# A change to a kernel

A Trainium2 kernel in raw Bass. Each change is traced through the code before it is run; then its result is given, and at the end why.

## The inputs

The reference program's inputs, by name, type and shape:

~~~text
x: float32 [64, 128, 256]
ctx_1024: float32 [64, 128, 256]
L0_attn_in_proj_w: float32 [1288, 256]
L0_attn_conv_w: float32 [768, 1, 4]
L0_attn_conv_b: float32 [768]
L0_attn_norm_w: float32 [512]
L0_attn_out_proj_w: float32 [256, 512]
L0_attn_dt_bias: float32 [8]
L0_attn_A_log: float32 [8]
L0_attn_D_param: float32 [8]
L0_xattn_Wq: float32 [256, 256]
L0_xattn_bq: float32 [256]
L0_xattn_Wk: float32 [256, 256]
L0_xattn_bk: float32 [256]
L0_xattn_Wv: float32 [256, 256]
L0_xattn_bv: float32 [256]
L0_xattn_Wo: float32 [256, 256]
L0_xattn_bo: float32 [256]
L0_ffn_wf: float32 [256, 256]
L0_ffn_uf: float32 [256, 256]
L0_ffn_bf: float32 [256]
L0_ffn_wi: float32 [256, 256]
L0_ffn_ui: float32 [256, 256]
L0_ffn_bi: float32 [256]
L0_ffn_wc: float32 [256, 256]
L0_ffn_uc: float32 [256, 256]
L0_ffn_bc: float32 [256]
L0_ffn_wo: float32 [256, 256]
L0_ffn_uo: float32 [256, 256]
L0_ffn_bo: float32 [256]
L0_ffn_in_c: float32 [256]
L1_attn_w_q: float32 [256, 256]
L1_attn_w_k: float32 [256, 64]
L1_attn_w_v: float32 [256, 64]
L1_attn_w_o: float32 [256, 256]
L1_attn_g: float32 [256]
L1_xattn_Wq: float32 [256, 256]
L1_xattn_bq: float32 [256]
L1_xattn_Wk: float32 [256, 256]
L1_xattn_bk: float32 [256]
L1_xattn_Wv: float32 [256, 256]
L1_xattn_bv: float32 [256]
L1_ffn_gate_w: float32 [8, 256]
L1_ffn_lb_bias: float32 [8]
L1_ffn_expert_gate_w: float32 [8, 128, 256]
L1_ffn_expert_up_w: float32 [8, 128, 256]
L1_ffn_expert_down_w: float32 [8, 256, 128]
L1_ffn_shared_gate_w: float32 [256, 256]
L1_ffn_shared_up_w: float32 [256, 256]
L1_ffn_shared_down_w: float32 [256, 256]
~~~

## The kernel

This version passes the check below. Parts that the changes do not touch are left out, as marked.

~~~python
from contextlib import ExitStack, contextmanager
import numpy as np
import concourse.bass as bass
from concourse import mybir
P = 128
D = 256
DI = 512
NH = 8
HD = 64
CONV = 4
XBC = DI + 2 * P
HEADS = 16
DH = 16
KV = 4
E = 8
# ... lines 16 to 20 left out
I32 = mybir.dt.int32
ALU = mybir.AluOpType
ACT = mybir.ActivationFunctionType
AX = mybir.AxisListType
ds = bass.ds
C_ID, C_UP, C_COS, C_SIN, C_RF, C_EVEN, C_ODD, C_IOTA, C_ONE, C_3_2, C_EVEN1, C_ODD1, C_END = (
    0, 128, 256, 272, 288, 304, 305, 306, 314, 442, 443, 444, 445)
TOKENS = 64 * P
PAIRS = E * (E - 1) // 2
SLOTS = (TOKENS + PAIRS * (P - 1)) // P
R_UP, R_SLOT, R_PAIR, R_STEP, R_TOK, R_END = np.cumsum([C_END, P, 1, PAIRS, 2 * PAIRS, TOKENS // P]).tolist()
ROW = 2 * D + 4
def constant_table():
# ... lines 34 to 47 left out
    t[:, C_IOTA:C_IOTA + E] = E - np.arange(E)
    t[:, C_ONE:C_ONE + P] = 1.0
# ... lines 50 to 52 left out
    t[:, R_PAIR:R_PAIR + PAIRS] = np.arange(PAIRS)
    pairs = np.array([(E - 1 - j, E - 1 - i) for j in range(E) for i in range(j)])
    t[:, R_STEP:R_STEP + 2 * (PAIRS - 1)] = (D * np.diff(pairs, axis=0)).T.reshape(-1)
    t[:, R_TOK:R_TOK + TOKENS // P] = np.arange(P)[:, None] + P * np.arange(TOKENS // P)[None, :]
    return t
SIGNALS = {
# ... lines 59 to 64 left out
    """.split(),
# ... lines 66 to 75 left out
    """.split(),
    "layer1": """
        s_shift s_guess s_n1 s_n2 s_n3 s_n4 s_n5 s_n6 s_n7 s_n8 s_n9 s_n10 s_n11
        d_shift d_guess d_n1 d_n2 d_n3 d_n4 d_n5 d_n6 d_n7 d_n8 d_n9 d_n10 d_n11
        g_shift g_guess g_n1 g_n2 g_n3 g_n4 g_n5 g_n6 g_n7 g_n8 g_n9 g_n10 g_n11
        w2_load0 w2_load1 w2_load2 w2_load3 w2_tr w2_hi w2_lo
        b_v b_vrow l1_bias s_xo s_u s_h s_x3 s_stats s_aggr s_seed s_rs s_xn s_tr s_hi s_lo s_qkv s_qr s_v s_qtr s_kT
        s_qT s_sc s_max s_exp s_ptr s_pt s_ptv s_pv s_rec s_rinv s_rtr s_rT s_o s_ohi s_olo s_proj s_x4
        d_stats d_aggr d_seed d_rs d_xn d_ctx d_x4b d_tr d_xcT d_qk d_vmm d_qk_sb d_v d_sc d_max
# ... lines 85 to 94 stand in the diff
        sp_passed pool_passed k_hlo k_acc k_y k_put0 k_put1 k_put2 k_put3 k_put4 k_put5 k_put6 k_put7
    """.split(),
}
def decoder(nc, args, xo_dram, cum_dram, table, out):
    (x, ctx, in_proj, conv_w, conv_b, norm_w, out_proj, dt_bias, A_log, D_param,
     c_Wq, c_bq, c_Wk, c_bk, c_Wv, c_bv, c_Wo, c_bo,
# ... lines 101 to 103 left out
    NB = x.shape[0]
    NT = NB * E
    with ExitStack() as stack:
        def sb(name, shape, dt=F32):
            return stack.enter_context(nc.sbuf_tensor(name, shape, dt))
        S = {name: stack.enter_context(nc.semaphore(name))
             for name in ["const_loaded", "p_stored", "t_table"] + [f"x_loaded{c}" for c in range(8)]}
        @contextmanager
        def phase(name):
            own = {n: nc.alloc_semaphore(name=n) for n in SIGNALS[name]}
            S.update(own)
            with nc.Block() as block_:
                yield block_
            nc.clear_and_free_semaphores(list(own.values()))
            nc.all_engine_barrier()
        bank = [stack.enter_context(nc.psum_tensor(f"bank{k}", [P, 512], F32)) for k in range(8)]
# ... lines 120 to 154 left out
        const = sb("const", [P, C_END])
        ident = const[:, C_ID:C_ID + P]
# ... lines 157 to 167 left out
        work = sb("work", [P, WORK])
# ... lines 169 to 219 left out
        def weights(pre, scratch, jobs):
# ... lines 221 to 226 left out
            def tensor(e, js=None):
                for j in js or range(len(jobs)):
                    _, n, _, _, sc = jobs[j]
# ... lines 230 to 239 left out
            def scalar(e, js=None):
                for j in js or range(len(jobs)):
                    _, n, dst, f, _ = jobs[j]
# ... lines 243 to 247 left out
            def scale(e, js):
# ... lines 249 to 252 left out
            def vector(e, js=None):
                for j in js or range(len(jobs)):
                    _, n, dst, f, _ = jobs[j]
# ... lines 256 to 260 left out
                    else:
                        e.scalar_tensor_tensor(out=place(1), in0=src, scalar=f, in1=place(0).bitcast(F32),
                                               op0=ALU.mult, op1=ALU.subtract).then_inc(S[pre + "_lo"], 1)
# ... lines 264 to 310 left out
        NQ = D + 2 * KV * DH
        w_s = sb("w_s", [P, 4 * NQ + 4 * D], F32R)
# ... lines 313 to 375 left out
        with phase("start") as block:
            @block.sync
            def _(e):
                e.dma_start(const[:, :], table[:, 0:C_END]).then_inc(S["const_loaded"], 16)
                e.dma_start(dt_stage, in_proj[DI + XBC:DI + XBC + NH, :]).then_inc(S["dt_loaded"], 16)
                w0[0](e, range(LATE[0]))
                for dst, src in ((qkv_raw[:, :, 0:D], s_wq.rearrange("(k p) n -> p k n", p=P)),
                                 (qkv_raw[:, :, D:D + KV * DH], s_wk.rearrange("(k p) n -> p k n", p=P)),
                                 (qkv_raw[:, :, D + KV * DH:NQ], s_wv.rearrange("(k p) n -> p k n", p=P)),
                                 (so_raw, s_wo.rearrange("(k p) n -> p k n", p=P)),
                                 (gcol, s_g.rearrange("(j p) -> p j", p=P)),
                                 (dbq, d_bq.rearrange("(j p) -> p j", p=P)),
                                 (dbk, d_bk.rearrange("(j p) -> p j", p=P)),
                                 (lbb, lb_bias.partition_broadcast(P)),
                                 (gate_stage, gate_w)):
                    with nc.allow_non_contiguous_dma(reason="small vectors, once"):
                        e.dma_start(dst, src).then_inc(S["l1_small"], 16)
                w0[0](e, LATE)
                e.wait_ge(S["p_kept"], 1)
                e.dma_start(cum_dram.rearrange("(k c) (h t) -> (c h) k t", k=NT // P, h=NH),
                            cumT.rearrange("p (k t) -> p k t", t=P)).then_inc(S["p_stored"], 16)
            @block.gpsimd
            def _(e):
                for c in range(NB // CHUNK):
                    e.dma_start(x_res[:, c * CHUNK * D:(c + 1) * CHUNK * D].rearrange("p (b d) -> p b d", d=D),
                                x[c * CHUNK:(c + 1) * CHUNK].rearrange("b t d -> t b d")).then_inc(S[f"x_loaded{c}"], 16)
                for dst, src in ((cw, conv_w.rearrange("(j p) o k -> p j (o k)", p=P)),
                                 (cb, conv_b.rearrange("(j p) -> p j", p=P)),
                                 (expA, A_log.partition_broadcast(P)), (dtb, dt_bias.partition_broadcast(P)),
                                 (dpar, D_param.partition_broadcast(P)),
                                 (gb[:, 0:2], bf.rearrange("(j p) -> p j", p=P)),
                                 (gb[:, 2:4], bi.rearrange("(j p) -> p j", p=P)),
                                 (gb[:, 4:6], bc.rearrange("(j p) -> p j", p=P)),
                                 (inc, in_c.rearrange("(j p) -> p j", p=P)),
                                 (bvc, c_bv.rearrange("(j p) -> p j", p=P)),
                                 (bqk_row[:, 0:D], c_bq.partition_broadcast(P)),
                                 (bqk_row[:, D:2 * D], c_bk.partition_broadcast(P)),
                                 (bo2_in, c_bo.partition_broadcast(P)), (bo_row, bo.partition_broadcast(P)),
                                 (nw_row, norm_w.partition_broadcast(P))):
                    with nc.allow_non_contiguous_dma(reason="small vectors, once"):
                        e.dma_start(dst, src).then_inc(S["small_loaded"], 16)
            @block.tensor
            def _(e):
# ... lines 419 to 474 left out
            def _(e):
                def take(p):
                    e.wait_ge(S["q_tr"], p + 1)
                    if past(p - 3): e.wait_ge(S["q_dt"], p - 3)
                    e.activation(q_x[p % 4].rearrange("p t c i -> p (t c i)"), x_bank[p % 2][:, :], ACT.Copy)\
                        .then_inc(S["q_xT"], 1)
                for p in range(PAIRS_OF_X):
                    take(p)
                    w0[2](e, jobs_of(p))
                e.wait_ge(S["q_dt"], PAIRS_OF_X)
                e.activation(q_dtT, dt_bank[:, :], ACT.Copy).then_inc(S["q_held"], 1)
                e.wait_ge(S["small_loaded"], 15 * 16)
                e.activation(expA, expA, ACT.Exp).then_inc(S["expA_ready"], 1)
                e.wait_ge(S["p_min"], 1)
                e.activation(pdt[1], pdt[1], ACT.Exp).then_inc(S["p_chain"], 1)
                e.wait_ge(S["p_chain"], 1)
                e.activation(pdt[3], pdt[1], ACT.Ln, bias=const[:, C_ONE:C_ONE + 1]).then_inc(S["p_act"], 1)
                w0[2](e, LATE)
                e.wait_ge(S["q_gate"], 1)
                e.activation(w_gate[:, :, :], small_bank[:, 2 * NH:2 * NH + 2 * E].rearrange("p (k n) -> p k n", k=2),
                             ACT.Copy).then_inc(S["b_gate"], 1)
                e.wait_ge(S["l1_wg"], 1)
                e.activation(w_sqkv[:, 0], qkv_raw, ACT.Copy).then_inc(S["l1_whi"], 1)
                e.activation(w_so[:, 0], so_raw, ACT.Copy).then_inc(S["l1_whi"], 1)
                e.wait_ge(S["p_cumT"], 1)
                e.activation(cumT, bank[6][:, :], ACT.Copy).then_inc(S["p_kept"], 1)
            @block.vector
            def _(e):
                n = 0
                def link(i):
                    nonlocal n
                    n += 1
                    i.then_inc(S["p_stats"], 1)
                    e.wait_ge(S["p_stats"], n)
# ... lines 509 to 553 left out
                e.tensor_scalar(nw_row, nw_row, float(np.sqrt(DI)), None, ALU.mult).then_inc(S["halved"], 1)
                e.tensor_copy(bvr[:, 0, :], bvc).then_inc(S["bv_hi"], 1)
                e.wait_ge(S["bv_hi"], 1)
                e.tensor_tensor(bvr[:, 1, :], bvc, bvr[:, 0, :].bitcast(F32), ALU.subtract).then_inc(S["bv_lo"], 1)
                e.wait_ge(S["halved"], 2)
                e.tensor_copy(d_state[:, :, :], inc.unsqueeze(2).to_broadcast([P, 2, P])).then_inc(S["start_state"], 1)
# ... lines 560 to 576 left out
                e.tensor_tensor(w_so[:, 1], so_raw, w_so[:, 0].bitcast(F32), ALU.subtract).then_inc(S["l1_wlo"], 1)
# ... lines 578 to 618 left out
        def attention_stage(pre, qT, kT, vx, kv_of, Pb, PT, rT, sc_banks, pt_banks, o_bank, o_free):
# ... lines 620 to 645 left out
            def maximum(e, b, g):
                e.wait_ge(S[pre + "_sc"], 4 * b + g + 1)
                e.tensor_reduce(a_nm[:, 4 * g:4 * g + 4], sc_banks[g % 2][:, :].rearrange("p (h k) -> p h k", k=P),
                                AX.X, ALU.max, negate=True).then_inc(S[pre + "_max"], 1)
# ... lines 650 to 659 left out
            def inverse(e, b):
                e.wait_ge(S[pre + "_exp"], 4 * b + 4)
                if past(b): e.wait_ge(S[pre + "_rtr"], b)
                e.reciprocal(a_ri, a_sum).then_inc(S[pre + "_rec"], 1)
                e.wait_ge(S[pre + "_rec"], b + 1)
                e.tensor_copy(a_wide.rearrange("p (h d) -> p h d", d=DH),
                              a_ri.unsqueeze(2).to_broadcast([P, HEADS, DH])).then_inc(S[pre + "_rinv"], 1)
# ... lines 667 to 675 left out
            def take(e, b, g):
                e.wait_ge(S[pre + "_ptr"], 4 * b + g + 1)
                if past(b): e.wait_ge(S[pre + "_pv"], b)
                e.activation(PT[:, 512 * g:512 * g + 512], pt_bank[:, :], ACT.Copy).then_inc(S[pre + "_pt"], 1)
# ... lines 680 to 689 left out
            def take_inverse(e, b):
                e.wait_ge(S[pre + "_rtr"], b + 1)
                if past(b): e.wait_ge(S[pre + "_o"], b)
                e.activation(rT, pt_bank[:, 0:D], ACT.Copy).then_inc(S[pre + "_rT"], 1)
# ... lines 694 to 715 left out
        with phase("layer0") as block:
            @block.sync
            def _(e):
# ... lines 719 to 756 left out
            def _(e):
# ... lines 758 to 916 left out
            def _(e):
                def hi(pre, b, dst, src, *free):
# ... lines 919 to 921 left out
                    e.activation(dst, src, ACT.Copy).then_inc(S[pre + "_hi"], 1)
                def take_T(ready, b, dst, src, done, *free):
# ... lines 924 to 926 left out
                    e.activation(dst, src, ACT.Copy).then_inc(S[done], 1)
# ... lines 928 to 942 left out
                def m_gate(b):
                    e.wait_ge(S["m_z"], b + 1)
                    if past(b): e.wait_ge(S["m_y2"], b)
                    e.activation(m_zg_, bank[2][:, :], ACT.Tanh, scale=0.5).then_inc(S["m_ztanh"], 1)
# ... lines 947 to 949 left out
                def m_tokens(b):
# ... lines 951 to 953 left out
                    e.activation(m_xt_, bank[1][:, :], ACT.Copy).then_inc(S["m_xt"], 1)
                def m_exp(b, half):
                    e.wait_ge(S["m_rel"], 2 * b + 1 + half)
                    e.activation(m_E[:, 4 * half:4 * half + 4, :], m_E[:, 4 * half:4 * half + 4, :], ACT.Exp,
                                 scale=-1.0).then_inc(S["m_exp"], 1)
# ... lines 959 to 973 left out
                def c_heads(b):
# ... lines 975 to 978 left out
                    for odd, mask in enumerate(c_masks):
                        e.activation(c_qT[:, odd], bank[3][:, 0:D].rearrange("p (k t) -> p k t", k=2),
                                     ACT.Copy, scale=mask).then_inc(S["c_qT"], 1)
# ... lines 982 to 992 left out
                def r_candidate(b):
# ... lines 994 to 998 left out
                    e.activation(r_xo_[:, :], bank[7][:, D:2 * D], ACT.Copy).then_inc(S["r_xo"], 1)
# ... lines 1000 to 1062 left out
            def _(e):
                def lo(pre, b, dst, src, high):
                    e.wait_ge(S[pre + "hi"], b + 1)
                    e.tensor_tensor(dst, src, high.bitcast(F32), ALU.subtract).then_inc(S[pre + "lo"], 1)
                def apply_norm(pre, b, dst, src, mean, rstd):
                    e.tensor_scalar(dst, src, mean, rstd, ALU.subtract, ALU.mult).then_inc(S[pre + "_xn"], 1)
# ... lines 1069 to 1106 left out
                def m_weights(b, half):
                    e.wait_ge(S["m_exp"], 2 * b + 1 + half)
                    part = m_E[:, 4 * half:4 * half + 4, :]
# ... lines 1110 to 1121 left out
                def m_root(b):
                    e.wait_ge(S["m_ss"], b + 1)
                    e.tensor_scalar(m_ss_, m_ss_, float(4 * DI * EPS), None, ALU.add).then_inc(S["m_seed"], 1)
                    if past(b): e.wait_ge(S["m_x1"], b)
                    rsqrt_seed(e, "m", b, m_ss_, m_xh_, m_t_, m_r_)
                def m_ylow(b):
                    e.wait_ge(S["m_yhi"], b + 1)
                    e.tensor_tensor(m_yT[:, 1], bank[1][:, :].rearrange("p (k t) -> p k t", t=P),
                                    m_yT[:, 0].bitcast(F32), ALU.subtract).then_inc(S["m_ylo"], 1)
# ... lines 1131 to 1251 left out
            def _(e):
# ... lines 1253 to 1257 left out
                def scale_tokens(b):
# ... lines 1259 to 1262 left out
                    e.tensor_tensor(m_xdt_.rearrange("p (h d) -> p h d", d=HD), x3,
                                    c_dt.unsqueeze(2).to_broadcast([P, NH, HD]), ALU.mult).then_inc(S["m_xdt"], 1)
                    e.wait_ge(S["m_xdt"], b + 1)
                    e.tensor_tensor(m_xD.rearrange("p (h d) -> p h d", d=HD), x3,
                                    dpar.unsqueeze(2).to_broadcast([P, NH, HD]), ALU.mult).then_inc(S["m_xd"], 1)
                def rotate(b):
# ... lines 1269 to 1271 left out
                    e.tensor_tensor(c_rot_.rearrange("p (h o d) -> p h o d", o=2, d=DH // 2),
                                    c_qk.rearrange("p (h o d) -> p h o d", o=2, d=DH // 2)[:, :, ::-1, :],
                                    const[:, C_SIN:C_SIN + DH].rearrange("p (o d) -> p o d", o=2).unsqueeze(1)
                                    .to_broadcast([P, 2 * HEADS, 2, DH // 2]), ALU.mult).then_inc(S["c_rot"], 1)
# ... lines 1276 to 1330 left out
        att1 = attention_stage("s", s_qT_, s_kT_.unsqueeze(1).to_broadcast([P, 2, P]), s_vx, lambda h: h % KV,
                               s_P, s_PT, s_rT_, [bank[2], bank[3]], [bank[4], bank[7]], bank[1], "s_x4")
        spare = [wk(D) for _ in range(2)] + [work[:, WORK - 4 * NB - D:WORK - 4 * NB], rows[:, 2 * D:3 * D]]
# ... lines 1334 to 1340 left out
        wide = []
        for x_ in range(E + 2):
            up_down = (rows_of(e_gate[x_], 0), rows_of(e_up[x_], 0)) if x_ < E else (rows_of(sh_gate, x_ - E), rows_of(sh_up, x_ - E))
            wide.append((*up_down, [w_gu[:, s, :, x_ * D:x_ * D + D].rearrange("p k (o r) -> p o k r", o=2) for s in range(2)]))
        for x_ in range(0, E, 2):
            wide.append((whole(e_down[x_]), whole(e_down[x_ + 1]),
                         [w[:, x_:x_ + 2, :].rearrange("p x (c d) -> p x c d", c=2) for w in w_dnp]))
        wide.append((rows_of(sh_down, 0), rows_of(sh_down, 1),
                     [w[:, E:E + 2, :].rearrange("p x (o d) -> p o x d", o=2) for w in w_dnp]))
        rpos_, wpos[0], rpos[0] = rpos[0], 0, 0
        def by_tile(a):
            return a.rearrange("p (b e) -> p b e", e=E)
        def by_pair(a):
            return a.rearrange("p (b q) -> p b q", q=PAIRS)
        t_prod = by_pair(wk(NB * PAIRS))
        r_hot = by_pair(w_s[:, 0:NB * PAIRS])
# ... lines 1357 to 1362 stand in the diff
        t_max, t_max2, t_key, t_key2, t_upper, t_lower, t_square, t_id, t_rcp = (wk(NB) for _ in range(9))
        t_table = wk(R_END - C_END)
        r_up, r_slot, r_pair, r_tok = (t_table[:, a - C_END:a - C_END + n] for a, n in
                                       ((R_UP, P), (R_SLOT, 1), (R_PAIR, PAIRS), (R_TOK, TOKENS // P)))
        r_step = [t_table[:, a - C_END:a - C_END + PAIRS - 1] for a in (R_STEP, R_STEP + PAIRS - 1)]
        HALF = 16
        t_tiles, t_ends = wk(PAIRS), [wk(PAIRS + HALF) for _ in range(6)]
        t_start, t_whole = wk(PAIRS), wk(PAIRS).bitcast(I32)
        t_gone, t_step = wk(PAIRS), wk(2 * PAIRS).rearrange("p (c q) -> p c q", c=2)
        t_owner = wk(2)
        t_place = wk(NB)
        t_sums, t_mean = wk(2 * E), wk(2 * E)
# ... lines 1375 to 1377 left out
        where = wk(4 * NB).rearrange("p (b f) -> p b f", f=4)
        owner = rows[0:1, 0:2 * SLOTS].bitcast(I32)
        logits = tab3[:, :, 0:E]
        rpos[0] = rpos_
        EARLY = NB - 4
        def choose(e, lo, hi, t_sig, hot, link):
            def at(a):
                return a[:, lo:hi]
            def wide(a):
                return at(a).unsqueeze(2).to_broadcast([P, hi - lo, E])
            def across(a):
                return a.unsqueeze(1).to_broadcast([P, hi - lo, E])
            def first_of_max(s_, max_, key_, first_):
                link(e.tensor_reduce(at(max_), at(s_), AX.X, ALU.max))
                link(e.tensor_tensor(at(t_tmp), at(s_), wide(max_), ALU.is_equal))
                link(e.tensor_tensor(at(t_tmp), at(t_tmp), across(const[:, C_IOTA:C_IOTA + E]), ALU.mult))
                link(e.tensor_reduce(at(key_), at(t_tmp), AX.X, ALU.max))
                link(e.tensor_tensor(at(first_), at(t_tmp), wide(key_), ALU.is_equal))
            e.wait_ge(S[t_sig], 1)
            link(e.tensor_scalar(at(t_s), at(t_s), 1.0, None, ALU.add))
            link(e.reciprocal(at(t_s), at(t_s)))
            yield
            first_of_max(t_s, t_max, t_key, t_first)
# ... lines 1401 to 1411 left out
            e.wait_ge(S["t_table"], 16)
            e.tensor_tensor(at(r_hot), at(t_id).unsqueeze(2).to_broadcast([P, hi - lo, PAIRS]),
                            r_pair.unsqueeze(1).to_broadcast([P, hi - lo, PAIRS]), ALU.is_equal).then_inc(S[hot], 1)
            yield
        with phase("layer1") as block:
            @block.sync
            def _(e):
                e.dma_start(dbv_row, d_bv.partition_broadcast(P)).then_inc(S["l1_bias"], 16)
                def load_output(b):
                    if past(b): e.wait_ge(S["s_u"], b)
                    e.dma_start(s_xo_, tile(xo_dram, b)).then_inc(S["s_xo"], 16)
                def load_context(b):
                    if past(b): e.wait_ge(S["d_tr"], b)
                    e.dma_start(d_ctx_, tile(ctx, b)).then_inc(S["d_ctx"], 16)
                def step(i):
                    b = i
                    if live(b):
                        load_output(b)
                    b = i - 2
                    if live(b):
                        load_context(b)
                def expert_weights():
                    for j, (*pair, _) in enumerate(wide):
                        if j >= 4: e.wait_ge(S["w2_tr"], j - 3)
                        for half, src in zip(halves[j % 4], pair):
                            e.dma_start(half, src).then_inc(S[f"w2_load{j % 4}"], 16)
                pipeline(e, 2, step, 0, expert_weights)
                e.wait_ge(S["s_proj"], NB)
                e.dma_start(t_table, table[:, C_END:R_END]).then_inc(S["t_table"], 16)
            @block.tensor
            def _(e):
# ... lines 1443 to 1450 left out
                e.wait_ge(S["w2_lo"], len(wide))
# ... lines 1452 to 1492 left out
                def d_turn(b):
                    e.wait_ge(S["d_exp"], b + 1)
                    e.transpose(bank[6][:, 0:P], d_P_, ident).then_inc(S["d_ptr"], 1)
# ... lines 1496 to 1571 left out
            def _(e):
                def copy(ready, count, dst, src, done, free=None):
                    if past(count): e.wait_ge(S[ready], count)
                    if free and past(free[1]): e.wait_ge(S[free[0]], free[1])
                    e.activation(dst, src, ACT.Copy).then_inc(S[done], 1)
# ... lines 1577 to 1581 left out
                def s_values(b):
                    e.wait_ge(S["s_qr"], 2 * b + 2)
                    if past(b): e.wait_ge(S["s_pv"], b)
                    e.activation(s_vx.rearrange("p (h d) -> p h d", d=VX)[:, :, 0:DH], bank[0][:, D + KV * DH:NQ].rearrange("p (h d) -> p h d", d=DH),
                                 ACT.Copy).then_inc(S["s_v"], 1)
                def s_heads(b):
                    e.wait_ge(S["s_qtr"], b + 1)
                    if past(4 * b): e.wait_ge(S["s_sc"], 4 * b)
                    e.activation(s_kT_, bank[0][:, D:D + P], ACT.Copy).then_inc(S["s_kT"], 1)
                    for odd, mask in enumerate(s_masks):
                        e.activation(s_qT_[:, odd], blocks(0, 2), ACT.Copy, scale=mask).then_inc(S["s_qT"], 1)
# ... lines 1593 to 1659 left out
                def early_scores(i):
                    if i == NB + 2:
                        e.wait_ge(S["s_proj"], NB)
                        e.wait_ge(S["g_lg"], EARLY)
                        e.activation(t_s[:, 0:EARLY], logits[:, 0:EARLY], ACT.Exp, scale=-1.0).then_inc(S["t_early"], 1)
                pipeline(e, 6, step, 0, expert_weights, early_scores)
            @block.vector
            def _(e):
                def lo(pre, b, dst, src, high):
                    e.wait_ge(S[pre + "hi"], b + 1)
                    e.tensor_tensor(dst, src, high.bitcast(F32), ALU.subtract).then_inc(S[pre + "lo"], 1)
# ... lines 1671 to 1687 left out
                def s_rotary(b):
# ... lines 1689 to 1691 left out
                    e.tensor_tensor(s_qr_[:, 0:D].rearrange("p (h d) -> p h d", d=DH),
                                    bank[0][:, 0:D].rearrange("p (h d) -> p h d", d=DH),
                                    rf.unsqueeze(1).to_broadcast([P, HEADS, DH]), ALU.mult).then_inc(S["s_qr"], 1)
# ... lines 1695 to 1705 left out
                def d_maximum(b):
                    e.wait_ge(S["d_sc"], b + 1)
                    if past(b): e.wait_ge(S["d_nmax"], b)
                    e.tensor_reduce(d_mx, bank[6][:, 0:P], AX.X, ALU.max).then_inc(S["d_max"], 1)
                    e.wait_ge(S["d_max"], b + 1)
                    if past(b): e.wait_ge(S["d_exp"], b)
                    e.tensor_scalar(d_nm, d_mx, -1.0 / float(np.sqrt(D)), None, ALU.mult).then_inc(S["d_nmax"], 1)
                def d_residual(b):
                    e.wait_ge(S["d_exp"], b + 1)
                    if past(b): e.wait_ge(S["d_x5"], b)
                    e.reciprocal(d_ri, d_sum).then_inc(S["d_rinv"], 1)
# ... lines 1717 to 1727 left out
                def g_logits(b):
                    e.wait_ge(S["g_sum"], b + 1)
                    e.tensor_tensor(tab[:, ds(b * TAB, E)], bank[5][:, D:D + E], lbb, ALU.add).then_inc(S["g_lg"], 1)
# ... lines 1731 to 1791 left out
                def expert_weights():
                    for j, (_, _, dst) in enumerate(wide):
                        e.wait_ge(S["w2_hi"], j + 1)
                        e.tensor_tensor(dst[1], bank[1 + j % 4][:, :].rearrange("p (o c r) -> p o c r", o=2, c=2),
                                        dst[0].bitcast(F32), ALU.subtract).then_inc(S["w2_lo"], 1)
                links = 0
                def link(i):
                    nonlocal links
                    links += 1
                    i.then_inc(S["t_link"], 1)
                    e.wait_ge(S["t_link"], links)
                early = choose(e, 0, EARLY, "t_early", "t_hot0", link)
# ... lines 1804 to 1807 left out
            @block.gpsimd
            def _(e):
                e.wait_ge(S["l1_bias"], 16)
                def newton(pre, b, cols):
                    rsqrt_newton(e, pre, b, cols[3], cols[4], cols[5])
                def add_bias(b):
                    e.wait_ge(S["d_xn"], b + 1)
                    e.tensor_tensor(x_res[:, ds(b * D, D)], x_res[:, ds(b * D, D)], dbv_row, ALU.add).then_inc(S["d_x4b"], 1)
                def step(i):
                    b = i - 13
                    if live(b):
                        newton("g", b, g_cols)
                    b = i - 11
                    if live(b):
                        newton("d", b, d_cols)
                        add_bias(b)
                    b = i - 8
                    if live(b):
# ... lines 1826 to 1930 stand in the diff
        f_T = [wr(2 * D).rearrange("p (s k t) -> p s k t", s=2, k=2) for _ in range(2)]
        f_hT = [wr(2 * D).rearrange("p (s k t) -> p s k t", s=2, k=2) for _ in range(2)]
        f_t = [wk(2 * P).rearrange("p (x i) -> p x i", x=2) for _ in range(2)]
        f_h_ = [wk(2 * P).rearrange("p (x i) -> p x i", x=2) for _ in range(2)]
        k_y_ = wk(8 * D).rearrange("p (r d) -> p r d", r=8)
        w_dn2 = [w.rearrange("p j d -> p (j d)") for w in w_dnp]
# ... lines 1937 to 1961 left out
        with phase("experts") as block:
            @block.sync
            def _(e):
                for r in range(RF):
                    e.wait_ge(S[f"f_put{r}"], 16 * (NB // RF))
                def load(i, r, turn):
                    if used(i, RK):
                        e.wait_ge(S[f"k_put{r}"], 16 * turn)
                        e.sem_inc(S["sp_passed"], 1)
                    src = slots.rearrange("(s p) d -> s p d", p=P)
                    src = src[i] if isinstance(i, int) else src[ds(i, 1)].rearrange("o p d -> p (o d)")
                    e.dma_start(k_row[:, r, :], src).then_inc(S[f"k_row{r}"], 16)
                rounds(e, SLOTS, RK, LK, lambda stage: stage(0, load))
                for r in range(RK):
# ... lines 1976 to 1981 stand in the diff
                    if used(i, 2): e.wait_ge(S["f_lo"], i - 1)
                    for c in range(2):
                        last = e.transpose(bank[6 + q][:, c * P:c * P + P], f_row[:, r, c * P:c * P + P], ident)
                    last.then_inc(S["f_tr"], 1)
                def up(i, r, turn):
                    q = r % 2
# ... lines 1988 to 1990 left out
                def turned(i, r, turn):
# ... lines 1992 to 1994 left out
                    for j in range(2):
                        last = e.transpose(bank[2 + q][:, j * P:j * P + P], f_h_[q][:, j, :], ident)
                    last.then_inc(S["f_htr"], 1)
                def down(i, r, turn):
# ... lines 1999 to 2001 left out
                    for j in range(2):
                        last = mm3(e, bank[4 + q][:, 0:D], (f_hT[q][:, 0, j, :], f_hT[q][:, 1, j, :]),
                                   (w_dnp[0][:, E + j, :], w_dnp[1][:, E + j, :]), j == 0, j == 1)
# ... lines 2005 to 2012 left out
                def k_transpose(i, r, turn):
# ... lines 2014 to 2016 left out
                    for c in range(2):
                        last = e.transpose(bank[6 + q][:, c * P:c * P + P], k_row[:, r, c * P:c * P + P], ident)
                    last.then_inc(S["k_tr"], 1)
                column = {}
                def columns(h, k):
# ... lines 2022 to 2026 left out
                    got = nc.values_load_multi_w_load_instructions(
                        owner[0:1, ds(2 * a, n)], engines=[mybir.EngineType.PE], min_val=0, max_val=(E - 1) * D,
                        skip_runtime_bounds_check_because="an expert's number times D")[1]
                    skip = 0 if not isinstance(h, int) else a - first
                    for m, value in enumerate(got):
# ... lines 2032 to 2042 left out
                def k_turned(i, r, turn):
# ... lines 2044 to 2046 left out
                    for x_ in range(2):
                        last = e.transpose(bank[2 + q][:, x_ * P:x_ * P + P], f_h_[q][:, x_, :], ident)
# ... lines 2049 to 2056 left out
                                   (w_dn2[0][:, of], w_dn2[1][:, of]), x_ == 0, x_ == 1)
                    last.then_inc(S["k_acc"], 1)
                def slot(stage):
                    stage(3, k_transpose)
                    stage(4, k_up)
                    stage(5, k_turned)
                    stage(6, k_down)
# ... lines 2064 to 2069 stand in the diff
                    if used(i, 2): e.wait_ge(S["f_gu"], i - 1)
                    e.activation(f_T[q][:, 0], bank[6 + q][:, 0:D].rearrange("p (k t) -> p k t", k=2), ACT.Copy)\
                        .then_inc(S["f_hi"], 1)
                def gate(i, r, turn):
                    q = r % 2
                    e.wait_ge(S["f_gu"], i + 1)
                    if used(i, 2): e.wait_ge(S["f_h"], i - 1)
                    e.activation(f_t[q], bank[q][:, :].rearrange("p (x o i) -> p x o i", x=2, o=2)[:, :, 0, :],
                                 ACT.Tanh, scale=0.5).then_inc(S["f_tanh"], 1)
                def hidden(i, r, turn):
# ... lines 2080 to 2082 left out
                    e.activation(f_hT[q][:, 0], bank[2 + q][:, 0:2 * P].rearrange("p (k t) -> p k t", k=2), ACT.Copy)\
# ... lines 2084 to 2089 left out
                def k_high(i, r, turn):
# ... lines 2091 to 2093 left out
                    e.activation(f_T[q][:, 0], bank[6 + q][:, 0:D].rearrange("p (k t) -> p k t", k=2), ACT.Copy)\
                        .then_inc(S["k_hi"], 1)
                def k_gate(i, r, turn):
# ... lines 2097 to 2099 left out
                    e.activation(f_t[q], bank[q][:, :].rearrange("p (x o i) -> p x o i", x=2, o=2)[:, :, 0, :],
                                 ACT.Tanh, scale=0.5).then_inc(S["k_tanh"], 1)
                def k_hidden(i, r, turn):
# ... lines 2103 to 2105 left out
                    e.activation(f_hT[q][:, 0], bank[2 + q][:, 0:2 * P].rearrange("p (k t) -> p k t", k=2), ACT.Copy)\
                        .then_inc(S["k_hhi"], 1)
                def slot(stage):
                    stage(3, k_high)
                    stage(4, k_gate)
                    stage(5, k_hidden)
# ... lines 2112 to 2117 stand in the diff
                    e.tensor_scalar(f_row[:, r, 0:D], x_res[:, ds(i * D, D)], tab[:, ds(i * TAB + 3 * NH, 1)],
                                    tab[:, ds(i * TAB + 3 * NH + 1, 1)], ALU.subtract, ALU.mult)
                    src = where[:, i] if isinstance(i, int) else where[:, ds(i, 1)].rearrange("p o f -> p (o f)")
                    e.tensor_copy(f_row[:, r, 2 * D:ROW].bitcast(I32), src.bitcast(I32)).then_inc(S["f_xn"], 1)
                def low(i, r, turn):
                    q = r % 2
                    e.wait_ge(S["f_hi"], i + 1)
                    e.tensor_tensor(f_T[q][:, 1], bank[6 + q][:, 0:D].rearrange("p (k t) -> p k t", k=2),
                                    f_T[q][:, 0].bitcast(F32), ALU.subtract).then_inc(S["f_lo"], 1)
# ... lines 2127 to 2136 left out
                def hidden(i, r, turn):
                    q = r % 2
                    e.wait_ge(S["f_hhi"], i + 1)
                    e.tensor_tensor(f_hT[q][:, 1], bank[2 + q][:, 0:2 * P].rearrange("p (k t) -> p k t", k=2),
                                    f_hT[q][:, 0].bitcast(F32), ALU.subtract).then_inc(S["f_hlo"], 1)
# ... lines 2142 to 2152 left out
                def k_low(i, r, turn):
                    q = r % 2
                    e.wait_ge(S["k_hi"], i + 1)
                    e.tensor_tensor(f_T[q][:, 1], bank[6 + q][:, 0:D].rearrange("p (k t) -> p k t", k=2),
                                    f_T[q][:, 0].bitcast(F32), ALU.subtract).then_inc(S["k_lo"], 1)
# ... lines 2158 to 2170 left out
                def k_hidden(i, r, turn):
                    q = r % 2
                    e.wait_ge(S["k_hhi"], i + 1)
                    e.tensor_tensor(f_hT[q][:, 1], bank[2 + q][:, 0:2 * P].rearrange("p (k t) -> p k t", k=2),
                                    f_hT[q][:, 0].bitcast(F32), ALU.subtract).then_inc(S["k_hlo"], 1)
# ... lines 2176 to 2187 left out
            def _(e):
                last_slot, last_token = e.to_reg(SLOTS * P - 1), e.to_reg(TOKENS - 1)
                def scatter(i, r, turn):
                    e.wait_ge(S["f_x6"], i + 1)
                    e.sem_inc(S["pool_passed"], 1)
                    e.indirect_dma_start(slots, bass.IndirectOffsetOnAxis(f_row[:, r, 2 * D + 3:ROW].bitcast(I32), 0),
                                         f_row[:, r, :], None, bounds_check=last_slot).then_inc(S[f"f_put{r}"], 16)
                rounds(e, NB, RF, LF, lambda stage: stage(5, scatter))
                def spread(i, r, turn):
                    e.wait_ge(S["k_y"], i + 1)
                    e.sem_inc(S["pool_passed"], 1)
                    e.indirect_dma_start(tokens_out,
                                         bass.IndirectOffsetOnAxis(k_row[:, r, 2 * D + 2:2 * D + 3].bitcast(I32), 0),
                                         k_y_[:, r, :], None, bounds_check=last_token, oob_is_err=False).then_inc(S[f"k_put{r}"], 16)
                rounds(e, SLOTS, RK, LK, lambda stage: stage(7, spread))
# ... lines 2203 to 2231 left out
~~~

## The check

Each version is built for the chip and then run in the instruction-level simulator with its race detector on. The run must end, and the outputs must be finite and agree with the reference within bounds. A version can fail by a data race, a semaphore race, a deadlock, NaN or inf, wrong values, a read of memory that it has not written, or a refusal by the build. The simulator fills memory that was never written with NaN and refuses most reads of bytes that still belong to an earlier tile.

## Change 1, to the kernel above

~~~diff
--- before.py
+++ after.py
@@ -85,10 +85,8 @@
         d_nmax d_exp d_ptr d_pt d_pv d_rinv d_x5 g_stats g_aggr g_seed g_rs g_xn g_tr g_xnT g_lg
         g_sum t_early t_link t_hot0
     """.split(),
-    "route": """
-        t_chain t_sig t_hot t_tiles t_prefix t_whole t_rank t_sums t_tot t_owner t_ownT t_ones
-    """.split(),
     "experts": """
+        t_chain t_sig t_hot t_tiles t_prefix t_whole t_begin t_rank t_sums t_tot t_owner t_ownT t_ones
         f_xn f_tr f_hi f_lo f_gu f_tanh f_tg f_h f_htr f_hhi f_hlo f_acc f_x6
         f_put0 f_put1 f_put2 f_put3 f_put4 f_put5 f_put6 f_put7
         k_row0 k_row1 k_row2 k_row3 k_row4 k_row5 k_row6 k_row7 k_tr k_hi k_lo k_gu k_tanh k_tg k_h k_htr k_hhi
@@ -1357,6 +1355,7 @@
         t_hot = r_hot.bitcast(F32)
         at_ = NB * PAIRS
         r_one, r_below, r_tiles = w_s[:, at_:at_ + P], w_s[:, at_ + P:at_ + 2 * P], w_s[:, at_ + 2 * P:at_ + 2 * P + PAIRS]
+        r_start, r_tile = w_s[0:1, at_ + 2 * P + PAIRS:at_ + 2 * P + 2 * PAIRS], w_s[:, at_ + 2 * P + 2 * PAIRS:at_ + 3 * P + 2 * PAIRS]
         r_before = by_pair(wr(NB * PAIRS))
         t_s, t_first, t_second = (by_tile(wk(NT)) for _ in range(3))
         t_mask, t_tmp = by_tile(rows[:, 2 * D:4 * D]), by_tile(r_tfi_[:, :, :].rearrange("p a b -> p (a b)"))
@@ -1826,105 +1825,104 @@
                         newton("s", b, s_cols)
                 pipeline(e, 13, step)
         SPARE = 16 * PAIRS
-        with phase("route") as block:
-            @block.tensor
-            def _(e):
-                e.wait_ge(S["t_ones"], 1)
-                e.wait_ge(S["t_hot"], 1)
-                for q in range(PAIRS):
-                    last = e.matmul(bank[7][0:NB, SPARE + 2 * q:SPARE + 2 * q + 2], r_hot[:, :, q], r_one[:, 0:2],
-                                    start=True, stop=True)
-                last.then_inc(S["t_tiles"], 1)
-                e.wait_ge(S["t_prefix"], 1)
-                e.matmul(bank[4][:, SPARE:SPARE + PAIRS], r_one[0:NB], r_tiles[0:NB], start=True, stop=True)\
-                    .then_inc(S["t_whole"], 1)
-                for g in range(4):
-                    e.matmul(bank[g][:, 0:SPARE], r_below, r_hot[:, 16 * g:16 * g + 16, :], start=True, stop=False)
-                    e.matmul(bank[g][:, 0:SPARE], r_one[0:NB], r_before[0:NB, 16 * g:16 * g + 16, :],
-                             start=False, stop=True).then_inc(S["t_rank"], 1)
-                e.wait_ge(S["t_sums"], 1)
-                e.matmul(bank[5][:, SPARE:SPARE + 2 * E], const[:, C_ONE:C_ONE + P], t_sums, start=True, stop=True)\
-                    .then_inc(S["t_tot"], 1)
-                e.wait_ge(S["t_owner"], 1)
-                for c in range(2):
-                    last = e.transpose(bank[6][0:1, c * P:c * P + SLOTS], t_owner[0:SLOTS, c:c + 1], ident[0:SLOTS, 0:SLOTS])
-                last.then_inc(S["t_ownT"], 1)
-            @block.scalar
-            def _(e):
-                e.activation(t_s[:, EARLY:], logits[:, EARLY:], ACT.Exp, scale=-1.0).then_inc(S["t_sig"], 1)
-                e.activation(r_one, const[:, C_ONE:C_ONE + P], ACT.Copy)
-                e.wait_ge(S["t_table"], 16)
-                e.activation(r_below, r_up, ACT.Copy).then_inc(S["t_ones"], 1)
-            @block.vector
-            def _(e):
-                n = 0
-                def link(i):
-                    nonlocal n
-                    n += 1
-                    i.then_inc(S["t_chain"], 1)
-                    e.wait_ge(S["t_chain"], n)
-                def wide(a):
-                    return a.unsqueeze(2).to_broadcast([P, NB, E])
-                def across(a):
-                    return a.unsqueeze(1).to_broadcast([P, NB, E])
-                for ends in t_ends:
-                    e.memset(ends, 0.0)
-                for part in choose(e, EARLY, NB, "t_sig", "t_hot", link):
-                    pass
-                e.tensor_scalar(where[:, :, 2].bitcast(I32), r_tok, 1.0, None, ALU.mult)
-                link(e.tensor_tensor(t_rcp, t_max, t_max2, ALU.add))
-                link(e.tensor_scalar(t_rcp, t_rcp, 1e-8, None, ALU.add))
-                link(e.reciprocal(t_rcp, t_rcp))
-                link(e.tensor_tensor(t_s, t_s, t_mask, ALU.mult))
-                link(e.tensor_tensor(t_s, t_s, wide(t_rcp), ALU.mult))
-                e.wait_ge(S["t_tiles"], 1)
-                link(e.tensor_scalar(r_tiles[0:NB], bank[7][0:NB, SPARE:SPARE + 2 * PAIRS].rearrange("p (q o) -> p q o", o=2)[:, :, 0],
-                                     1.0, None, ALU.mult))
-                e.tensor_tensor(r_before[0:NB], r_up[0:NB, 0:NB].unsqueeze(2).to_broadcast([NB, NB, PAIRS]),
-                                r_tiles[0:NB].bitcast(F32).unsqueeze(1).to_broadcast([NB, NB, PAIRS]), ALU.mult)\
-                    .then_inc(S["t_prefix"], 1)
-                e.wait_ge(S["t_whole"], 1)
-                link(e.tensor_scalar(t_whole, bank[4][:, SPARE:SPARE + PAIRS], float(P - 1), None, ALU.add))
-                link(e.tensor_scalar(t_whole, t_whole, 7, None, ALU.arith_shift_right))
-                link(e.tensor_scalar(t_ends[0][:, HALF:], t_whole, 1.0, None, ALU.mult))
-                for k, s_ in enumerate((1, 2, 4, 8, 16)):
-                    link(e.tensor_tensor(t_ends[k + 1][:, HALF:], t_ends[k][:, HALF:], t_ends[k][:, HALF - s_:HALF - s_ + PAIRS],
-                                         ALU.add))
-                link(e.tensor_tensor(t_start, t_ends[5][:, HALF:], t_ends[0][:, HALF:], ALU.subtract))
-                link(e.tensor_tensor(t_gone, r_slot.to_broadcast([P, PAIRS]), t_ends[5][:, HALF:], ALU.is_ge))
-                for c in range(2):
-                    link(e.tensor_tensor(t_step[:, c, 0:PAIRS - 1], t_gone[:, 0:PAIRS - 1], r_step[c], ALU.mult))
-                e.tensor_reduce(t_owner, t_step[:, :, 0:PAIRS - 1], AX.X, ALU.add).then_inc(S["t_owner"], 1)
-                e.tensor_reduce(t_sums[:, 0:E], t_s.rearrange("p b e -> p e b"), AX.X, ALU.add)
-                e.tensor_reduce(t_sums[:, E:2 * E], t_mask.rearrange("p b e -> p e b"), AX.X, ALU.add).then_inc(S["t_sums"], 1)
-                for key, is_ in ((t_upper, t_first), (t_lower, t_second)):
-                    e.tensor_tensor(is_, across(const[:, C_IOTA:C_IOTA + E]), wide(key), ALU.is_equal).then_inc(S["t_chain"], 1)
-                for g in range(4):
-                    e.wait_ge(S["t_rank"], g + 1)
-                    e.scalar_tensor_tensor(out=t_prod[:, 16 * g:16 * g + 16],
-                                           in0=t_start.unsqueeze(1).to_broadcast([P, 16, PAIRS]),
-                                           scalar=float(P), in1=by_pair(bank[g][:, 0:SPARE]), op0=ALU.mult, op1=ALU.add)\
-                        .then_inc(S["t_chain"], 1)
-                n += 6
+        def route_tensor(e):
+            e.wait_ge(S["t_ones"], 1)
+            e.wait_ge(S["t_hot"], 1)
+            for q in range(PAIRS):
+                last = e.matmul(bank[7][0:NB, SPARE + 2 * q:SPARE + 2 * q + 2], r_hot[:, :, q], r_one[:, 0:2],
+                                start=True, stop=True)
+            last.then_inc(S["t_tiles"], 1)
+            e.wait_ge(S["t_prefix"], 1)
+            e.matmul(bank[4][:, SPARE:SPARE + PAIRS], r_one[0:NB], r_tiles[0:NB], start=True, stop=True)\
+                .then_inc(S["t_whole"], 1)
+            for g in range(4):
+                e.matmul(bank[g][:, 0:SPARE], r_below, r_hot[:, 16 * g:16 * g + 16, :], start=True, stop=False)
+                e.matmul(bank[g][:, 0:SPARE], r_one[0:NB], r_before[0:NB, 16 * g:16 * g + 16, :],
+                         start=False, stop=False)
+            e.wait_ge(S["t_begin"], 1)
+            for g in range(4):
+                e.matmul(bank[g][:, 0:SPARE], r_tile[0:1], r_start.unsqueeze(1).to_broadcast([1, 16, PAIRS]),
+                         start=False, stop=True).then_inc(S["t_rank"], 1)
+            e.wait_ge(S["t_sums"], 1)
+            e.matmul(bank[5][:, SPARE:SPARE + 2 * E], const[:, C_ONE:C_ONE + P], t_sums, start=True, stop=True)\
+                .then_inc(S["t_tot"], 1)
+            e.wait_ge(S["t_owner"], 1)
+            for c in range(2):
+                last = e.transpose(bank[6][0:1, c * P:c * P + SLOTS], t_owner[0:SLOTS, c:c + 1], ident[0:SLOTS, 0:SLOTS])
+            last.then_inc(S["t_ownT"], 1)
+        def route_scalar(e):
+            e.activation(t_s[:, EARLY:], logits[:, EARLY:], ACT.Exp, scale=-1.0).then_inc(S["t_sig"], 1)
+            e.activation(r_one, const[:, C_ONE:C_ONE + P], ACT.Copy)
+            e.activation(r_tile, const[:, C_ONE:C_ONE + P], ACT.Copy, scale=float(P))
+            e.wait_ge(S["t_table"], 16)
+            e.activation(r_below, r_up, ACT.Copy).then_inc(S["t_ones"], 1)
+        def route_vector(e):
+            n = 0
+            def link(i):
+                nonlocal n
+                n += 1
+                i.then_inc(S["t_chain"], 1)
                 e.wait_ge(S["t_chain"], n)
-                link(e.tensor_tensor(t_prod, t_prod, t_hot, ALU.mult))
-                link(e.tensor_reduce(t_place, t_prod, AX.X, ALU.add))
-                e.tensor_scalar(where[:, :, 3].bitcast(I32), t_place, 1.0, None, ALU.mult)
-                e.wait_ge(S["t_tot"], 1)
-                link(e.tensor_scalar(t_mean[:, E:2 * E], bank[5][:, SPARE + E:SPARE + 2 * E], 1.0, None, ALU.max))
-                link(e.reciprocal(t_mean[:, E:2 * E], t_mean[:, E:2 * E]))
-                link(e.scalar_tensor_tensor(out=t_mean[:, 0:E], in0=bank[5][:, SPARE:SPARE + E], scalar=0.5,
-                                            in1=t_mean[:, E:2 * E], op0=ALU.mult, op1=ALU.mult))
-                for c, is_ in enumerate((t_first, t_second)):
-                    e.tensor_tensor(is_, is_, across(t_mean[:, 0:E]), ALU.mult).then_inc(S["t_chain"], 1)
-                for c, is_ in enumerate((t_first, t_second)):
-                    n += 1
-                    e.wait_ge(S["t_chain"], n)
-                    e.tensor_reduce(where[:, :, c], is_, AX.X, ALU.add)
-                e.wait_ge(S["t_ownT"], 1)
-                for c in range(2):
-                    e.tensor_scalar(owner.rearrange("p (s c) -> p c s", c=2)[:, c], bank[6][0:1, c * P:c * P + SLOTS],
-                                    float(D * (E - 2 + c)), None, ALU.add)
+            def wide(a):
+                return a.unsqueeze(2).to_broadcast([P, NB, E])
+            def across(a):
+                return a.unsqueeze(1).to_broadcast([P, NB, E])
+            for ends in t_ends:
+                e.memset(ends, 0.0)
+            for part in choose(e, EARLY, NB, "t_sig", "t_hot", link):
+                pass
+            e.tensor_scalar(where[:, :, 2].bitcast(I32), r_tok, 1.0, None, ALU.mult)
+            link(e.tensor_tensor(t_rcp, t_max, t_max2, ALU.add))
+            link(e.tensor_scalar(t_rcp, t_rcp, 1e-8, None, ALU.add))
+            link(e.reciprocal(t_rcp, t_rcp))
+            link(e.tensor_tensor(t_s, t_s, t_mask, ALU.mult))
+            link(e.tensor_tensor(t_s, t_s, wide(t_rcp), ALU.mult))
+            e.wait_ge(S["t_tiles"], 1)
+            link(e.tensor_scalar(r_tiles[0:NB], bank[7][0:NB, SPARE:SPARE + 2 * PAIRS].rearrange("p (q o) -> p q o", o=2)[:, :, 0],
+                                 1.0, None, ALU.mult))
+            e.tensor_tensor(r_before[0:NB], r_up[0:NB, 0:NB].unsqueeze(2).to_broadcast([NB, NB, PAIRS]),
+                            r_tiles[0:NB].bitcast(F32).unsqueeze(1).to_broadcast([NB, NB, PAIRS]), ALU.mult)\
+                .then_inc(S["t_prefix"], 1)
+            e.wait_ge(S["t_whole"], 1)
+            link(e.tensor_scalar(t_whole, bank[4][:, SPARE:SPARE + PAIRS], float(P - 1), None, ALU.add))
+            link(e.tensor_scalar(t_whole, t_whole, 7, None, ALU.arith_shift_right))
+            link(e.tensor_scalar(t_ends[0][:, HALF:], t_whole, 1.0, None, ALU.mult))
+            for k, s_ in enumerate((1, 2, 4, 8, 16)):
+                link(e.tensor_tensor(t_ends[k + 1][:, HALF:], t_ends[k][:, HALF:], t_ends[k][:, HALF - s_:HALF - s_ + PAIRS],
+                                     ALU.add))
+            e.tensor_tensor(r_start, t_ends[5][0:1, HALF:], t_ends[0][0:1, HALF:], ALU.subtract).then_inc(S["t_begin"], 1)
+            link(e.tensor_tensor(t_gone, r_slot.to_broadcast([P, PAIRS]), t_ends[5][:, HALF:], ALU.is_ge))
+            for c in range(2):
+                link(e.tensor_tensor(t_step[:, c, 0:PAIRS - 1], t_gone[:, 0:PAIRS - 1], r_step[c], ALU.mult))
+            e.tensor_reduce(t_owner, t_step[:, :, 0:PAIRS - 1], AX.X, ALU.add).then_inc(S["t_owner"], 1)
+            e.tensor_reduce(t_sums[:, 0:E], t_s.rearrange("p b e -> p e b"), AX.X, ALU.add)
+            e.tensor_reduce(t_sums[:, E:2 * E], t_mask.rearrange("p b e -> p e b"), AX.X, ALU.add).then_inc(S["t_sums"], 1)
+            for key, is_ in ((t_upper, t_first), (t_lower, t_second)):
+                e.tensor_tensor(is_, across(const[:, C_IOTA:C_IOTA + E]), wide(key), ALU.is_equal).then_inc(S["t_chain"], 1)
+            for g in range(4):
+                e.wait_ge(S["t_rank"], g + 1)
+                e.tensor_tensor(t_prod[:, 16 * g:16 * g + 16], by_pair(bank[g][:, 0:SPARE]),
+                                t_hot[:, 16 * g:16 * g + 16], ALU.mult)\
+                    .then_inc(S["t_chain"], 1)
+            n += 6
+            e.wait_ge(S["t_chain"], n)
+            link(e.tensor_reduce(t_place, t_prod, AX.X, ALU.add))
+            e.tensor_scalar(where[:, :, 3].bitcast(I32), t_place, 1.0, None, ALU.mult)
+            e.wait_ge(S["t_tot"], 1)
+            link(e.tensor_scalar(t_mean[:, E:2 * E], bank[5][:, SPARE + E:SPARE + 2 * E], 1.0, None, ALU.max))
+            link(e.reciprocal(t_mean[:, E:2 * E], t_mean[:, E:2 * E]))
+            link(e.scalar_tensor_tensor(out=t_mean[:, 0:E], in0=bank[5][:, SPARE:SPARE + E], scalar=0.5,
+                                        in1=t_mean[:, E:2 * E], op0=ALU.mult, op1=ALU.mult))
+            for c, is_ in enumerate((t_first, t_second)):
+                e.tensor_tensor(is_, is_, across(t_mean[:, 0:E]), ALU.mult).then_inc(S["t_chain"], 1)
+            for c, is_ in enumerate((t_first, t_second)):
+                n += 1
+                e.wait_ge(S["t_chain"], n)
+                e.tensor_reduce(where[:, :, c], is_, AX.X, ALU.add)
+            e.wait_ge(S["t_ownT"], 1)
+            for c in range(2):
+                link(e.tensor_scalar(owner.rearrange("p (s c) -> p c s", c=2)[:, c], bank[6][0:1, c * P:c * P + SLOTS],
+                                     float(D * (E - 2 + c)), None, ALU.add))
         wpos[0] = rpos[0] = 0
         f_row = wk(8 * ROW).rearrange("p (r d) -> p r d", r=8)
         k_row = f_row
@@ -1976,6 +1974,7 @@
                     e.wait_ge(S[f"k_put{r}"], 16 * len(range(r, SLOTS, RK)))
             @block.tensor
             def _(e):
+                route_tensor(e)
                 def transpose(i, r, turn):
                     q = r % 2
                     e.wait_ge(S["f_xn"], i + 1)
@@ -2064,6 +2063,7 @@
                 rounds(e, SLOTS, RK, LK, slot, columns)
             @block.scalar
             def _(e):
+                route_scalar(e)
                 def high(i, r, turn):
                     q = r % 2
                     e.wait_ge(S["f_tr"], i + 1)
@@ -2112,6 +2112,7 @@
                 rounds(e, SLOTS, RK, LK, slot)
             @block.vector
             def _(e):
+                route_vector(e)
                 def norm(i, r, turn):
                     if used(i, RF):
                         e.wait_ge(S[f"f_put{r}"], 16 * turn)
~~~

### Trace

1. The diff, in order.
- SIGNALS: "route" disappears. Its twelve names plus `t_begin` join "experts".
- `w_s`: new views `r_start` (partition 0, PAIRS columns) and `r_tile` (P columns).
- The route phase becomes `route_tensor`, `route_scalar` and `route_vector`. A third matmul with K=1 is added into banks 0..3, with the wait on `t_begin`.
- The vector side writes `r_start` instead of `t_start`, multiplies the bank by `t_hot` in one op, and links the `owner` writes.
- Three calls put the routines at the head of the experts engines. The clear and barrier between the phases are gone.

2. Semaphore names. The routines use t_chain, t_sig, t_hot, t_tiles, t_prefix, t_whole, t_begin, t_rank, t_sums, t_tot, t_owner, t_ownT and t_ones, all in the new list. `t_table` is allocated outside the phases and is not cleared by them. Experts holds roughly 65 names, against the 256 semaphores on the core, of which some are reserved. The lookups in `S` happen when the routines are called inside the phase, so the names exist.

3. Space in `w_s`. NQ = 256 + 128 = 384, so the width is 1536 + 1024 = 2560. `at_` = 64*28 = 1792, r_one 1792..1920, r_below 1920..2048, r_tiles 2048..2076. `r_start` takes 2076..2104 and `r_tile` takes 2104..2232. There is no overlap and the end is inside 2560. Both are first written after the barrier that ends layer1, so the layer1 attention weights there are no longer read. The printed experts operands outside the route routines do not come from `w_s`; lines 1937 to 1961 are left out.

4. Who writes the new operands? `r_tile` is written by ScalarE with scale 128, before `activation(r_below, ...)` whose increment is `t_ones`. The Trainium skill gives ScalarE a strict FIFO queue, and PE waits on `t_ones` first. `r_start` is written by the subtract that increments `t_begin`; its inputs `t_ends[5]` and `t_ends[0]` were linked. PE waits `t_begin` >= 1 before reading. All 28 columns of partition 0 are written.

5. Shapes of the third matmul. Stationary `r_tile[0:1]` is [1,128]; moving is [1,16,28], or 448 columns; output is `bank[g][:, 0:448]`, 1792 bytes in a 2048-byte bank. Both operands start at partition 0 and are F32R, written by engines into F32R views. 448 is even and so is the inner run of 28. The inner step is one element.

6. Are the open groups harmed? Banks 0..3 each get start=True, then two accumulates with stop only on the last. Between them no other start falls in banks 0..3: `t_whole` uses bank 4 and precedes them, `t_tiles` uses bank 7, and `t_tot` bank 5 follows. The has_written bits of each bank survive until the third product adds to them.

7. Values. The old sum was start*128 + bank, then times hot. Now the bank holds below + before + 128*start and is multiplied by `t_hot`. Starts are at most about 91 and tile counts at most 128, small integers that carry exactly; the accumulator is fp32. For g=0 the slice is 0..16, for g=3 it is 48..64, and `t_hot[:, 16*g:16*g+16]` matches `t_prod`. The result is the same. `t_start` has no remaining reader in the new code.

8. Could PE and VectorE wait on each other? PE: t_hot, t_tiles out, t_prefix, t_whole out, rank parts, t_begin, t_rank 1..4 out, t_sums, t_tot out, t_owner, t_ownT out. Vector: t_prefix, wait t_whole, t_begin, t_owner, t_sums, then waits t_rank 1, 2, 3, 4, t_tot and t_ownT. Every PE wait is fed before the vector wait that depends on it. No cycle.

9. Counting `t_chain`. After the links come two is_equal increments and four products: `n += 6` matches. One link was removed, the product with `t_hot`, along with its increment. Later two products increment and the loop adds 1 twice. The two `owner` ops add two links. Each wait before an unsynchronised read demands the full count, so no wait can be met early by a later increment.

10. The serious question: `wpos[0] = rpos[0] = 0` makes `f_row` and the buffers after it cover the route buffers in `work`, now without a barrier. `f_row` is columns 0..4128; `t_prod` is 0..1792 and the others follow. `norm(0)` is the first writer, on VectorE, after `route_vector`. Foreign readers of those buffers: PE reads `t_sums`, and vector waited `t_tot`; PE reads `t_owner`, and vector waited `t_ownT`; ScalarE reads `r_up`, and PE's `t_tiles` follows `t_ones`, which vector waited for. ScalarE's `t_s` write is covered by `t_sig`. Vector's own reads precede the final link.

11. Scratch in `wr`: `f_T` lands over `r_before`. ScalarE writes `f_T[0]` in `high` after `f_tr`, which is PE's transpose after the rank matmuls that read `r_before`. The Trainium skill states that matmuls complete in program order. PE in turn waits for `f_xn`, which comes after all route vector work. `f_t`, `f_hT` and `f_h_` follow further down that chain. Printed Pool work starts at `f_x6`, and printed SP work at `f_put`.

12. PSUM. The first token transpose writes bank 6, where vector reads row 0 for `owner`. PE waits `f_xn` >= 1; the increment follows vector's wait on both linked owner ops. Banks 7, 4 and 5 were read by linked ops. Banks 0..3 were read by products counted in `t_chain`. No bank is reopened while a vector read runs.

13. Do `where` and `owner` reach their readers? `norm` copies `where[:, i]` on the same engine. The skill warns that such a read can be stale with no semaphore. Columns 0 and 1 are written by reduces without increments, but two later ops, the linked `owner` writes, finish and are waited for first; VectorE is FIFO. Columns 2 and 3 are older still. PE's `values_load` of `owner` comes in the slot rounds, after it waited on `f_xn`. The two new links are what carry the read of columns 0 and 1 of `where`.

14. Legality. The product has one PSUM and one SBUF input. The K=1 subtract stays at partition 0. No Pool op touches PSUM, and no new narrow PSUM write appears.

15. Forecast. The riskiest new access is `norm(0)` overwriting route scratch and reading `where` with no barrier. It is closed by `link(e.tensor_scalar(owner...` together with the waits on `t_tot` and `t_ownT`; `f_xn` extends the order to PE and ScalarE. The residual doubt is the left-out experts lines. A pass is expected.

Verdict before the run: it passes the check (chance of passing: 88 in 100).

### Result

The version passed the check. It also gave the right result on a Trainium2 chip.

## Why change 1 passed

A near version failed with a data race:

~~~text
RaceCondition: Single-core race (core 0)
READ(work) without proper synchronization with prior op WRITE(work) which is DVE instruction #7750, but this READ is only synchronized with DVE instructions through #7749.
Prior Instruction I-13989 : DVE TensorReduce wait:S[t_chain]>=49 out=[dt.float32@work_set+8848:[[9104, 128], [4, 64]]] in=[dt.float32@work_set+2304:[[9104, 128], [8, 64], [1, 8]]] op=AluOpType.add axis=AxisListType.X 
Current Instruction I-13996 : DVE TensorCopy out=[dt.int32@work_set+512:[[9104, 128], [1, 4]]] in=[dt.int32@work_set+8848:[[9104, 128], [1, 4]]]  update:S[f_xn]++1
~~~

From that version to this one (the hunks that bear on the fault; 6 others are left out):

~~~diff
--- before.py
+++ after.py
@@ -1918,6 +1922,6 @@
             e.wait_ge(S["t_ownT"], 1)
             for c in range(2):
-                e.tensor_scalar(owner.rearrange("p (s c) -> p c s", c=2)[:, c], bank[6][0:1, c * P:c * P + SLOTS],
-                                float(D * (E - 2 + c)), None, ALU.add)
+                link(e.tensor_scalar(owner.rearrange("p (s c) -> p c s", c=2)[:, c], bank[6][0:1, c * P:c * P + SLOTS],
+                                     float(D * (E - 2 + c)), None, ALU.add))
         wpos[0] = rpos[0] = 0
         f_row = wk(8 * ROW).rearrange("p (r d) -> p r d", r=8)
~~~

Without the clear and barrier between the phases, `where` must be finished before `norm` reads it on VectorE. `e.tensor_reduce(where[:, :, c], is_, AX.X, ALU.add)` carries no increment. In this version `link(e.tensor_scalar(owner...` follows both reduces; each `owner` write increments `t_chain` and is waited for. VectorE is a strict FIFO queue (skill page), so that wait also covers the earlier reduces.

The near version leaves those two writes unlinked. Its message names the pair: the TensorReduce at `wait:S[t_chain]>=49`, writing from work_set+8848 with step 4 (column 0 of `where`), and the TensorCopy that reads four words from work_set+8848 and increments `f_xn`. The reduce is DVE #7750, and DVE was synchronised only through #7749, likely the second `is_` product, which the next reduce's wait at 50 certifies. The rule comes from the message. The VectorE skill page adds that the pipeline DRAIN does not make a same-engine read-after-write safe.

The same two links finish the reads of bank 6 and the writes of `owner` before `f_xn` lets PE proceed. `r_start` is ordered by `t_begin`, and `r_tile` by `t_ones` behind it on ScalarE's FIFO queue.

The trace in hindsight. The forecast was right. Step 13 decided it: it saw that the reduces have no increments and that the two linked `owner` writes cover them, which is exactly what the near version lacks.

Step 9 is false twice. "One link was removed": two were, the `t_start` subtract (now incrementing `t_begin`) and the product with `t_hot`; with two links added the net is zero. "Each wait before an unsynchronised read demands the full count": the first `where` reduce waits one short, the near version's 49 of 50. It is safe because the two products finish in order.

The pass settles step 15's doubt about the left-out experts lines for this check, and the chip result was right too.

To carry over. When a barrier between phases is removed, list the last writes that carry no increment and check that a later counted op on the same in-order engine is waited for before the next phase reads them, same-engine reads included.
